# A change to a kernel

A Trainium2 kernel in raw Bass for eight cores. Each change is traced through the code before it is run; then its result is given, and at the end why.

## The inputs

From the reference program:

~~~python
kernel_name = 'mk_metaformer_d1_conv_nchw512_r2_3c65c9'
~~~

The reference program's inputs, by name, type and shape, before any split over the cores:

~~~text
x: float32 [8, 256, 32, 32]
L0_conv_wq: float32 [256, 256]
L0_conv_bq: float32 [256]
L0_conv_wk: float32 [256, 256]
L0_conv_bk: float32 [256]
L0_conv_wv: float32 [256, 256]
L0_conv_bv: float32 [256]
L0_conv_wo: float32 [256, 256]
L0_conv_bo: float32 [256]
L0_ffn_W_gate: float32 [256, 8]
L0_ffn_b_gate: float32 [8]
L0_ffn_W_thr: float32 [256, 1]
L0_ffn_b_thr: float32 [1]
L0_ffn_W_exp: float32 [8, 256, 256]
L0_ffn_b_exp: float32 [8, 256]
~~~

## The kernel

This version passes the check below. Parts that the changes do not touch are left out, as marked.

~~~python
from contextlib import ExitStack
import concourse.bass as bass
import concourse.mybir as mybir
from concourse.alu_op_type import AluOpType as ALU
F32 = mybir.dt.float32
F32R = mybir.dt.float32r
ACT = mybir.ActivationFunctionType
AX = mybir.AxisListType
CORES = 8
P = 128
C, SIDE = 256, 32
L = SIDE * SIDE
K2 = C // P
TILES = L // P
PAIRS = TILES // 2
HEADS, HD = 8, 32
E = 8
EPS_ATT = 1e-6
EPS_LN1 = 1e-6
EPS_LN2 = 1e-5
THRESHOLD = 0.25
NO_WEIGHT = 1e-30
GC = 10
WC = GC + E * C
CM = C + 2
STACK = 96
ROWS = E + 1
ACCS = 5
EXPERT_BANKS = 3
WARM_UP = 5
BRIDGE = 1
GATE_OPS = 8
GROUPS = [slice(0, GC + 2 * C)] + [slice(GC + 2 * g * C, GC + 2 * (g + 1) * C) for g in (1, 2, 3)]
PIECES = [(0, 0), (1, 0), (0, 1), (1, 1), (0, 2), (1, 2), (0, 3), (1, 3)]
DVE_PIECES = (0, 1, 2, 3, 4)
def need(engine, semaphore, count):
    if count > 0:
        engine.wait_ge(semaphore, count)
def real(t):
    return 0 <= t < TILES
def pair(p):
    return slice(2 * p, 2 * p + 2)
def half(i):
    return slice(i * P, (i + 1) * P)
def build(nc, x_cm, x_tm, wk, wq, wv, wo, b_kq, b_gate, b_value, w_gated, b_exp, out):
    ctx = ExitStack()
    with ctx:
        def sb(name, shape, dt=F32):
            return ctx.enter_context(nc.sbuf_tensor(name, shape, dt))
        def bank(name):
            return ctx.enter_context(nc.psum_tensor(name, [P, 512], F32))
        def sem(name):
            return ctx.enter_context(nc.semaphore(name))
        def f32(ap):
            return ap.bitcast(F32)
        ident = sb("ident", [P, P])
        ones = sb("ones", [P, P])
        mask = sb("mask", [P, K2, P])
        zeros = sb("zeros", [P, E])
# ... lines 60 to 79 left out
        be = sb("be", [STACK, C], F32R)
        x_in = sb("x_in", [P, PAIRS, K2, 2 * P])
        x_tok = sb("x_tok", [P, TILES, C])
        x_res = sb("x_res", [P, TILES, C])
        sums1 = sb("sums1", [P, TILES, 6])
        stats1 = sb("stats1", [P, TILES, 2])
        var1 = sb("var1", [P, TILES])
        rstd1 = sb("rstd1", [P, TILES])
        shift1 = sb("shift1", [P, TILES])
        mean1 = sb("mean1", [P, TILES])
        n1 = sb("n1", [P, TILES, C])
        k_e = sb("k_e", [P, TILES, C])
        k_o = sb("k_o", [P, TILES, C])
        k_acc = sb("k_acc", [P, 2, C])
        k_fold = sb("k_fold", [P, C])
        k_sum = sb("k_sum", [P, C])
        xk = sb("xk", [P, K2 * C])
        kv = sb("kv", [P, K2, P])
        mix = sb("mix", [P, K2, CM])
        q_t = sb("q_t", [P, TILES, C])
        q_e = sb("q_e", [P, TILES, C])
        q_o = sb("q_o", [P, TILES, C])
        q_dot = sb("q_dot", [P, 2, 2, C])
        den = sb("den", [P, TILES, HEADS])
        den_e = sb("den_e", [P, TILES, HEADS])
        z = sb("z", [P, TILES, HEADS])
        qz = sb("qz", [P, 2, 2, C])
        q_turn = sb("q_turn", [P, 2, 2, K2, P])
        x2 = sb("x2", [P, 4, C])
        square = sb("square", [P, C])
        power = sb("power", [P, 4])
        var2 = sb("var2", [P, 4])
        rstd2 = sb("rstd2", [P, 4])
        n2_hi = sb("n2_hi", [P, 2, K2, P], F32R)
        n2_lo = sb("n2_lo", [P, 2, K2, P], F32R)
        logit = sb("logit", [P, 2, E + 1])
        neg_max = sb("neg_max", [P, 2])
        thr_exp = sb("thr_exp", [P, 2])
# ... lines 118 to 124 left out
        w_stack = sb("w_stack", [P, 2, STACK], F32R)
        w_turn = sb("w_turn", [STACK, 2, P], F32R)
        acc = sb("acc", [P, 2, C])
        acc_last = sb("acc_last", [P, 2, C])
        scaled = sb("scaled", [P, 2, 2, C])
        scaled7 = sb("scaled7", [P, 2, C])
        b_term = sb("b_term", [P, 2, C])
        pair_sum = sb("pair_sum", [P, C])
        bias_sum = sb("bias_sum", [P, C])
        triple = sb("triple", [P, C])
        y = sb("y", [P, TILES, C])
        banks = [bank(f"bank{i}") for i in range(8)]
        k_banks = q_banks = banks[0:4]
        expert_banks = banks[0:EXPERT_BANKS]
        p_be = banks[3]
        turn_banks = banks[4:6]
        p_o, p_tq = banks[4], banks[5]
        p_xk, p_kv = banks[6], banks[7]
        mix_banks = (p_xk, p_kv)
        p_tn, p_g = banks[6], banks[7]
        G_EXP = GC + C + 2
        g_exp = p_g[:, G_EXP:G_EXP + E]
        g_sum = p_g[:, G_EXP + E:G_EXP + E + 1]
        chosen = p_g[:, G_EXP + 2 * E:G_EXP + 3 * E]
        w_sum = p_g[:, G_EXP + 3 * E:G_EXP + 3 * E + 1]
        def expert_bank(t, n):
            return expert_banks[(4 * t + n) % EXPERT_BANKS]
        def expert_columns(t, e):
            return expert_bank(t, (e - 1) // 2)[:, (e - 1) % 2 * C:((e - 1) % 2 + 1) * C]
        ld_w = [sem("ld_wk"), sem("ld_wq")]
        ld_wv, ld_wo, ld_bkq, ld_bog, ld_bv, ld_be = (
            sem(n) for n in ("ld_wv", "ld_wo", "ld_bkq", "ld_bog", "ld_bv", "ld_be"))
        ld_e = [sem(f"ld_e{g}") for g in range(len(GROUPS))]
        cm_loaded = [sem(f"cm_loaded{p}") for p in range(PAIRS)]
        tm_loaded = [sem(f"tm_loaded{p}") for p in range(PAIRS)]
        y_stored = sem("y_stored")
        const_set, ones_set = sem("const_set"), sem("ones_set")
        w_mean_done, w_set_in = sem("w_mean_done"), sem("w_set_in")
        wo_mean, wo_set, bo_mean_set = sem("wo_mean"), sem("wo_set"), sem("bo_mean_set")
# ... lines 164 to 169 left out
        keys_added, k_acc_step, k_fold_set = sem("keys_added"), sem("k_acc_step"), sem("k_fold_set")
        ksum_done, k_sum_set, xk_set, kv_done = sem("ksum_done"), sem("k_sum_set"), sem("xk_set"), sem("kv_done")
        kv_set, mix_done, mix_set = sem("kv_set"), sem("mix_done"), sem("mix_set")
        q_projected, q_t_set, q_exp_set, q_set = sem("q_projected"), sem("q_t_set"), sem("q_exp_set"), sem("q_set")
        q_dot_dve, q_dot_gp, den_set, den_e_set, z_set = (
            sem("q_dot_dve"), sem("q_dot_gp"), sem("den_set"), sem("den_e_set"), sem("z_set"))
# ... lines 176 to 186 left out
        CONSTS = 8 + P // HD
        def flat(ap):
            return ap.rearrange("p k l -> p (k l)")
        def heads(ap):
            return ap.rearrange("p t (h d) -> p (t h) d", h=HEADS)
        block = ctx.enter_context(nc.Block())
        @block.sync
        def _(sp):
            def load_image(p):
                sp.dma_start(x_in[:, p].rearrange("p k l -> p (k l)"), x_cm[p]).then_inc(cm_loaded[p], 16)
            def load_tokens(p):
                sp.dma_start(x_tok[:, pair(p)].rearrange("p t c -> p (t c)"), x_tm[p]).then_inc(tm_loaded[p], 16)
            def load_experts(g):
                at = GROUPS[g]
                width = at.stop - at.start
                sp.dma_start(we_raw[:, :, at], w_gated[:, 2 * at.start:2 * at.stop].rearrange("p (k c) -> p k c", c=width)
                             ).then_inc(ld_e[g], 16)
            def load_projection(n, m):
                sp.dma_start(wkq_t[:, n], m).then_inc(ld_w[n], 16)
# ... lines 206 to 231 left out
        def _(gp):
# ... lines 233 to 243 left out
            for h in range(P // HD):
                at = slice(h * HD, (h + 1) * HD)
                gp.memset(mask[at, :, at], 1.0).then_inc(const_set, 1)
            gp.wait_ge(const_set, CONSTS)
            def scale_input(p):
                gp.wait_ge(stats1_set, 2 * p + 2)
                gp.tensor_scalar(var1[:, pair(p)], stats1[:, pair(p), 1], EPS_LN1, 1.0, ALU.add, ALU.mult).then_inc(var1_set, 1)
                gp.wait_ge(var1_set, p + 1)
                gp.tensor_tensor(rstd1[:, pair(p)], var1[:, pair(p)], neg_half[:, 0:2], ALU.pow).then_inc(rstd1_set, 1)
                gp.wait_ge(rstd1_set, p + 1)
                for t in (2 * p, 2 * p + 1):
                    gp.tensor_scalar(shift1[:, t:t + 1], stats1[:, t, 0:1], rstd1[:, t:t + 1], -1.0,
                                     ALU.mult, ALU.mult).then_inc(shift1_set, 1)
            def add_up_keys(p):
                gp.wait_ge(k_set, p + 1)
                if p > 1:
                    gp.wait_ge(k_acc_step, p - 1)
                gp.tensor_tensor(k_acc[:, :], k_o[:, pair(0)] if p == 1 else k_acc[:, :], k_o[:, pair(p)],
                                 ALU.add).then_inc(k_acc_step, 1)
            def fold_keys():
                gp.wait_ge(k_acc_step, PAIRS - 1)
                gp.tensor_tensor(k_fold[:, :], k_acc[:, 0], k_acc[:, 1], ALU.add).then_inc(k_fold_set, 1)
            def add_bias(p):
                if p == 0:
                    gp.wait_ge(ld_bog, 16)
                gp.wait_ge(tm_loaded[p], 16)
                gp.tensor_tensor(x_res[:, pair(p)], x_tok[:, pair(p)], b_o.unsqueeze(1).to_broadcast([P, 2, C]),
                                 ALU.add).then_inc(x_res_set, 1)
            def experts_low(n):
                k, cols = PIECES[n][0], GROUPS[PIECES[n][1]]
                gp.wait_ge(we_hi_set, n + 1)
                gp.tensor_tensor(we_lo[:, k, cols], we_raw[:, k, cols], f32(we_hi[:, k, cols]),
                                 ALU.subtract).then_inc(we_lo_gp, 1)
            def dot_queries(p):
                gp.wait_ge(k_sum_set, 1)
                gp.wait_ge(q_set, p + 1)
                need(gp, den_set, p - 1)
                gp.tensor_tensor(q_dot[:, p % 2], q_o[:, pair(p)], k_sum[:, :].unsqueeze(1).to_broadcast([P, 2, C]),
                                 ALU.mult).then_inc(q_dot_gp, 1)
            def scale_queries(p):
                gp.wait_ge(z_set, p + 1)
                need(gp, q_turned, p - 1)
                gp.tensor_tensor(heads(qz[:, p % 2]), heads(q_o[:, pair(p)]),
                                 z[:, pair(p)].rearrange("p t h -> p (t h)").unsqueeze(2).to_broadcast([P, 2 * HEADS, HD]),
                                 ALU.mult).then_inc(qz_gp, 1)
            def scale_tokens(t):
                i = t % 4
                gp.wait_ge(power_set, t + 1)
                need(gp, w_scale_set, t - 3)
                gp.tensor_scalar(var2[:, i:i + 1], power[:, i:i + 1], 1.0 / C, EPS_LN2, ALU.mult, ALU.add).then_inc(rstd2_step, 1)
                gp.wait_ge(rstd2_step, 2 * t + 1)
                gp.tensor_tensor(rstd2[:, i:i + 1], var2[:, i:i + 1], neg_half[:, 0:1], ALU.pow).then_inc(rstd2_step, 1)
            def stack_weights(t):
                i, row = t % 2, w_row[:, t % 4]
                gp.wait_ge(w_set, t + 1)
                need(gp, w_turned, t - 1)
                gp.tensor_copy(w_stack[:, i, 0:ROWS], row).then_inc(w_stack_step, 1)
                gp.tensor_copy(w_stack[:, i, 64:64 + ROWS], row).then_inc(w_stack_step, 1)
                gp.wait_ge(w_stack_step, 3 * t + 1)
                gp.tensor_tensor(w_stack[:, i, 32:32 + ROWS], row, f32(w_stack[:, i, 0:ROWS]),
                                 ALU.subtract).then_inc(w_stack_step, 1)
            def add_pair(t):
                gp.wait_ge(scaled_set, 2 * t + 2)
                need(gp, bias_sum_set, t)
                gp.tensor_tensor(pair_sum[:, :], scaled[:, t % 2, 0], scaled[:, t % 2, 1], ALU.add).then_inc(pair_set, 1)
            def add_seventh(t):
                gp.wait_ge(scaled7_set, t + 1)
                gp.wait_ge(pair_set, t + 1)
                need(gp, triple_set, t)
                gp.tensor_tensor(bias_sum[:, :], pair_sum[:, :], scaled7[:, t % 2], ALU.add).then_inc(bias_sum_set, 1)
            def add_biases(t):
                gp.wait_ge(b_term_set, t + 1)
                gp.wait_ge(bias_sum_set, t + 1)
                need(gp, y_set, t)
                gp.tensor_tensor(triple[:, :], bias_sum[:, :], b_term[:, t % 2], ALU.add).then_inc(triple_set, 1)
            def finish(t):
                gp.wait_ge(acc_step, ACCS * (t + 1))
                gp.wait_ge(triple_set, t + 1)
                gp.tensor_tensor(y[:, t], acc[:, t % 2], triple[:, :], ALU.add).then_inc(y_set, 1)
            def step(s):
                if s > 0:
                    if real(s + 1):
                        scale_tokens(s + 1)
                    add_seventh(s - 1)
                stack_weights(s)
                if s == 1:
                    scale_queries(2)
                    dot_queries(3)
                if s == 3:
                    scale_queries(3)
                if s > 0:
                    add_biases(s - 1)
                    finish(s - 1)
                if s == 0:
                    add_bias(3)
                if s < TILES - 1:
                    add_pair(s)
            scale_input(0)
            scale_input(1)
            scale_input(2)
            scale_input(3)
            add_up_keys(1)
            add_up_keys(2)
            add_up_keys(3)
            fold_keys()
            add_bias(0)
            experts_low(5)
            experts_low(6)
            experts_low(7)
            dot_queries(1)
            add_bias(1)
            scale_queries(1)
            scale_tokens(0)
            scale_tokens(1)
            add_bias(2)
            dot_queries(2)
            for s in range(TILES):
                step(s)
        @block.scalar
        def _(act):
            act.dma_start(b_v[:, :], b_value).then_inc(ld_bv, 16)
            def biases_in(n):
                act.wait_ge(ld_bkq, 16)
                at = slice(n * C, (n + 1) * C)
                act.activation(b_kq1[:, at], b_raw[:, at], ACT.Identity, bias=1.0).then_inc(bias_set, 1)
            def output_weights():
                act.wait_ge(ld_wo, 16)
                act.wait_ge(const_set, CONSTS)
                for k in range(K2):
                    act.activation(wo_c[:, k, 0:C], wo_raw[:, k], ACT.Copy, scale=-1.0 / C,
                                   accum_out=wo_c[:, k, C:C + 1]).then_inc(wo_mean, 1)
                for k in range(K2):
                    act.wait_ge(wo_mean, k + 1)
                    act.activation(wo_c[:, k, 0:C], wo_raw[:, k], ACT.Identity, bias=wo_c[:, k, C:C + 1]).then_inc(wo_set, 1)
            def output_bias():
                act.wait_ge(ld_bog, 16)
                act.activation(bo_copy[:, :], b_o, ACT.Copy, scale=1.0 / C, accum_out=bo_mean[:, :]).then_inc(bo_mean_set, 1)
            def biases_high():
                act.wait_ge(ld_be, 16)
                act.activation(be_top[:, :], be_raw[:, :], ACT.Copy).then_inc(be_hi_set, 1)
                act.activation(be[0:64, :], be_raw[0:64, :], ACT.Copy).then_inc(be_hi_set, 1)
            def experts_high(n):
                k, g = PIECES[n]
                act.wait_ge(ld_e[g], 16)
                act.activation(we_hi[:, k, GROUPS[g]], we_raw[:, k, GROUPS[g]], ACT.Copy).then_inc(we_hi_set, 1)
            def normalise(p):
                act.wait_ge(shift1_set, 2 * p + 2)
                for t in (2 * p, 2 * p + 1):
                    act.activation(n1[:, t], x_tok[:, t], ACT.Identity, bias=shift1[:, t:t + 1],
                                   scale=rstd1[:, t:t + 1]).then_inc(n1_set, 1)
            def keys_exp(p):
                if p == 0:
                    act.wait_ge(const_set, CONSTS)
                act.wait_ge(k_t_set, 2 * p + 2)
                act.activation(flat(k_e[:, pair(p)]), k_banks[p][:, :], ACT.Exp, bias=neg_one[:, :]).then_inc(k_exp_set, 1)
            def queries_exp(p):
                act.wait_ge(q_t_set, 2 * p + 2)
                act.activation(flat(q_e[:, pair(p)]), q_banks[p][:, :] if p < 2 else flat(q_t[:, pair(p)]), ACT.Exp,
                               bias=neg_one[:, :]).then_inc(q_exp_set, 1)
            def key_sums_out():
                act.wait_ge(ksum_done, 1)
                act.activation(k_sum[:, :], p_tq[:, 0:C], ACT.Copy).then_inc(k_sum_set, 1)
            def products_out():
                act.wait_ge(keys_added, PAIRS)
                act.activation(xk[:, :], p_xk[:, :], ACT.Copy).then_inc(xk_set, 1)
            def mix_out():
                for d in range(K2):
                    act.wait_ge(mix_done, d + 1)
                    act.activation(mix[:, d], mix_banks[d][:, 0:CM], ACT.Copy).then_inc(mix_set, 1)
            def queries_out(p):
                act.wait_ge(q_turned, p + 1)
                need(act, attended, 2 * (p - 1))
                act.activation(q_turn[:, p % 2].rearrange("p t k l -> p (t k l)"), p_tq[:, :], ACT.Copy).then_inc(q_turn_set, 1)
            def token_power(t):
                i = t % 4
                act.wait_ge(x2_set, 2 * t + 1)
                need(act, rstd2_step, 2 * (t - 4) + 1)
                act.activation(square[:, :], x2[:, i], ACT.Square, accum_out=power[:, i:i + 1]).then_inc(power_set, 1)
            def tokens_high(t):
                act.wait_ge(n_turned, t + 1)
                need(act, experts_done, 4 * (t - 1))
                act.activation(flat(n2_hi[:, t % 2]), p_tn[:, 0:C], ACT.Copy).then_inc(n2_hi_set, 1)
            def gate_exp(t):
                i = t % 2
                act.wait_ge(gate_step, GATE_OPS * t + 1)
                act.activation(thr_exp[:, i:i + 1], logit[:, i, E:E + 1], ACT.Exp, scale=-1.0).then_inc(thr_exp_set, 1)
                act.wait_ge(gate_step, GATE_OPS * t + 2)
                act.activation(g_exp, logit[:, i, 0:E], ACT.Exp, bias=neg_max[:, i:i + 1],
                               accum_out=g_sum).then_inc(g_exp_set, 1)
            def scale_pair(t):
                i = t % 2
                act.wait_ge(experts_done, 4 * t + 2)
                act.wait_ge(w_scale_set, t + 1)
                need(act, pair_set, t - 1)
                act.activation(scaled[:, i, 0], expert_columns(t, 3), ACT.Copy, scale=w_scale[:, i, 3:4]).then_inc(scaled_set, 1)
                act.activation(scaled[:, i, 1], expert_columns(t, 4), ACT.Copy, scale=w_scale[:, i, 4:5]).then_inc(scaled_set, 1)
            def scale_seventh(t):
                i = t % 2
                act.wait_ge(experts_done, 4 * t + 4)
                need(act, bias_sum_set, t - 1)
                act.activation(scaled7[:, i], expert_columns(t, 7), ACT.Copy, scale=w_scale[:, i, 7:8]).then_inc(scaled7_set, 1)
            def weights_out(t):
                act.wait_ge(w_turned, t + 1)
                need(act, be_done, t - 1)
                to_turn = p_tq if t == TILES - 1 else p_be
                act.activation(w_turn[:, t % 2], to_turn[0:STACK, 0:P], ACT.Copy).then_inc(w_turn_set, 1)
            def bias_out(t):
                act.wait_ge(be_done, t + 1)
                need(act, triple_set, t - 1)
                act.activation(b_term[:, t % 2], p_be[:, 0:C], ACT.Copy).then_inc(b_term_set, 1)
            def step(s):
                gate_exp(s)
                if s > 0:
                    scale_seventh(s - 1)
                if real(s + 1):
                    tokens_high(s + 1)
                if s % 2 == 0 and real(s + 2):
                    queries_out(s // 2 + 1)
                if s < TILES - 1:
                    scale_pair(s)
                if s > 0:
                    bias_out(s - 1)
                if real(s + 2):
                    token_power(s + 2)
                weights_out(s)
            biases_in(0)
            keys_exp(0)
            normalise(0)
            biases_in(1)
            normalise(1)
            keys_exp(1)
            normalise(2)
            keys_exp(2)
            experts_high(0)
            normalise(3)
            keys_exp(3)
            experts_high(1)
            experts_high(2)
            output_bias()
            queries_exp(0)
            output_weights()
            experts_high(3)
            key_sums_out()
            products_out()
            experts_high(4)
            experts_high(5)
            experts_high(6)
            queries_exp(1)
            experts_high(7)
            biases_high()
            queries_out(0)
            mix_out()
            queries_exp(2)
            token_power(0)
            tokens_high(0)
            token_power(1)
            queries_exp(3)
            for s in range(TILES):
                step(s)
        @block.vector
        def _(dve):
            def weights_in(n):
                dve.wait_ge(w_mean_done, n + 1)
                for k in range(K2):
                    dve.tensor_tensor(kq_w[n][:, k], turn_banks[n][:, 0:C], wkq_t[:, n, k], ALU.add).then_inc(w_set_in, 1)
            def biases_low():
                dve.wait_ge(be_hi_set, 1)
                dve.tensor_tensor(be[64:STACK, :], be_raw[64:STACK, :], f32(be_top[64:STACK, :]),
                                  ALU.subtract).then_inc(be_set, 1)
            def experts_low(n):
                k, cols = PIECES[n][0], GROUPS[PIECES[n][1]]
                dve.wait_ge(we_hi_set, n + 1)
                dve.tensor_tensor(we_lo[:, k, cols], we_raw[:, k, cols], f32(we_hi[:, k, cols]),
                                  ALU.subtract).then_inc(we_lo_dve, 1)
            def input_stats(p):
                dve.wait_ge(tm_loaded[p], 16)
                for t in (2 * p, 2 * p + 1):
                    dve.bn_stats(sums1[:, t], x_tok[:, t]).then_inc(sums1_set, 1)
                for t in (2 * p, 2 * p + 1):
                    dve.wait_ge(sums1_set, t + 1)
                    dve.bn_aggr(stats1[:, t], sums1[:, t]).then_inc(stats1_set, 1)
            def input_means():
                dve.wait_ge(bo_mean_set, 1)
                dve.wait_ge(stats1_set, TILES)
                dve.tensor_scalar(mean1[:, :], stats1[:, :, 0], bo_mean[:, :], None, ALU.add).then_inc(mean1_set, 1)
            def keys_out(p):
                if p == 0:
                    dve.wait_ge(bias_set, 1)
                dve.wait_ge(k_projected, 2 * p + 2)
                dve.wait_ge(rstd1_set, p + 1)
                for i in range(2):
                    t, at = 2 * p + i, slice(i * C, (i + 1) * C)
                    dve.scalar_tensor_tensor(k_banks[p][:, at], k_banks[p][:, at], rstd1[:, t:t + 1], b_kq1[:, 0:C],
                                             ALU.mult, ALU.add).then_inc(k_t_set, 1)
            def keys_map(p):
                dve.wait_ge(k_exp_set, p + 1)
                dve.scalar_tensor_tensor(flat(k_o[:, pair(p)]), flat(k_e[:, pair(p)]), 1.0, k_banks[p][:, :],
                                         ALU.min, ALU.max).then_inc(k_set, 1)
            def queries_in(p):
                if p == 0:
                    dve.wait_ge(bias_set, 2)
                dve.wait_ge(q_projected, 2 * p + 2)
                for i in range(2):
                    t, at = 2 * p + i, slice(i * C, (i + 1) * C)
                    dve.scalar_tensor_tensor(q_banks[p][:, at] if p < 2 else q_t[:, t], q_banks[p][:, at], rstd1[:, t:t + 1],
                                             b_kq1[:, C:2 * C], ALU.mult, ALU.add).then_inc(q_t_set, 1)
            def queries_map(p):
                dve.wait_ge(q_exp_set, p + 1)
                dve.scalar_tensor_tensor(flat(q_o[:, pair(p)]), flat(q_e[:, pair(p)]), 1.0,
                                         q_banks[p][:, :] if p < 2 else flat(q_t[:, pair(p)]),
                                         ALU.min, ALU.max).then_inc(q_set, 1)
            def dot_queries(p):
                dve.wait_ge(k_sum_set, 1)
                dve.wait_ge(q_set, p + 1)
                dve.tensor_tensor(q_dot[:, p % 2], q_o[:, pair(p)], k_sum[:, :].unsqueeze(1).to_broadcast([P, 2, C]),
                                  ALU.mult).then_inc(q_dot_dve, 1)
            def denominator_sums(p):
                if p == 0:
                    dve.wait_ge(q_dot_dve, 1)
                else:
                    dve.wait_ge(q_dot_gp, p)
                dve.tensor_reduce(den[:, pair(p)].rearrange("p t h -> p (t h)"), heads(q_dot[:, p % 2]), AX.X,
                                  ALU.add).then_inc(den_set, 1)
            def invert_denominators(p):
                dve.wait_ge(den_set, p + 1)
                dve.tensor_scalar(den_e[:, pair(p)], den[:, pair(p)], EPS_ATT, None, ALU.add).then_inc(den_e_set, 1)
                dve.wait_ge(den_e_set, p + 1)
                dve.reciprocal(z[:, pair(p)], den_e[:, pair(p)]).then_inc(z_set, 1)
            def scale_queries(p):
                dve.wait_ge(z_set, p + 1)
                dve.tensor_tensor(heads(qz[:, p % 2]), heads(q_o[:, pair(p)]),
                                  z[:, pair(p)].rearrange("p t h -> p (t h)").unsqueeze(2).to_broadcast([P, 2 * HEADS, HD]),
                                  ALU.mult).then_inc(qz_dve, 1)
            def mask_kv():
                dve.wait_ge(kv_done, 1)
                dve.wait_ge(const_set, CONSTS)
                dve.tensor_tensor(flat(kv[:, :, :]), p_kv[:, 0:C], flat(mask[:, :, :]), ALU.mult).then_inc(kv_set, 1)
            def residual(t):
                dve.wait_ge(attended, t + 1)
                dve.wait_ge(x_res_set, t // 2 + 1)
                if t == 0:
                    dve.wait_ge(mean1_set, 1)
                need(dve, n_turned, t - 3)
                need(dve, w_stack_step, 3 * (t - 3))
                need(dve, power_set, t - 3)
                dve.scalar_tensor_tensor(x2[:, t % 4], p_o[:, 0:C], mean1[:, t:t + 1], x_res[:, t],
                                         ALU.subtract, ALU.add).then_inc(x2_set, 1)
                dve.tensor_tensor(w_row[:, t % 4, E:ROWS], mean1[:, t:t + 1], p_o[:, C:C + 1], ALU.subtract).then_inc(x2_set, 1)
            def tokens_low(t):
                dve.wait_ge(n2_hi_set, t + 1)
                dve.tensor_tensor(flat(n2_lo[:, t % 2]), p_tn[:, 0:C], f32(flat(n2_hi[:, t % 2])),
                                  ALU.subtract).then_inc(n2_lo_set, 1)
            def gate_logits(t):
                i = t % 2
                if t == 0:
                    dve.wait_ge(ld_bog, 16)
                dve.wait_ge(gated, t + 1)
                dve.wait_ge(rstd2_step, 2 * t + 2)
                dve.scalar_tensor_tensor(logit[:, i], p_g[:, 0:E + 1], rstd2[:, t % 4:t % 4 + 1], b_g,
                                         ALU.mult, ALU.add).then_inc(gate_step, 1)
                dve.wait_ge(gate_step, GATE_OPS * t + 1)
                dve.tensor_reduce(neg_max[:, i:i + 1], logit[:, i, 0:E], AX.X, ALU.max, negate=True).then_inc(gate_step, 1)
            def gate_choice(t):
                i = t % 2
                at = slice(i, i + 1)
                dve.wait_ge(thr_exp_set, t + 1)
                dve.tensor_scalar(thr_den[:, at], thr_exp[:, at], 1.0, 1.0 / THRESHOLD, ALU.add, ALU.mult).then_inc(gate_step, 1)
                dve.wait_ge(gate_step, GATE_OPS * t + 3)
                dve.reciprocal(thr_inv[:, at], thr_den[:, at]).then_inc(gate_step, 1)
                dve.wait_ge(gate_step, GATE_OPS * t + 4)
                dve.wait_ge(g_exp_set, t + 1)
                dve.tensor_tensor(cut[:, at], g_sum, thr_inv[:, at], ALU.mult).then_inc(gate_step, 1)
                dve.wait_ge(gate_step, GATE_OPS * t + 5)
                dve.scalar_tensor_tensor(chosen, g_exp, cut[:, at], zeros[:, :], ALU.subtract, ALU.max,
                                         accum_out=w_sum).then_inc(gate_step, 1)
                dve.wait_ge(gate_step, GATE_OPS * t + 6)
                dve.tensor_scalar(w_top[:, at], w_sum, NO_WEIGHT, None, ALU.max).then_inc(gate_step, 1)
                dve.wait_ge(gate_step, GATE_OPS * t + 7)
                dve.reciprocal(w_inv[:, at], w_top[:, at]).then_inc(gate_step, 1)
                dve.wait_ge(gate_step, GATE_OPS * t + 8)
                need(dve, scaled7_set, t - 1)
                dve.tensor_scalar(w_scale[:, i], chosen, w_inv[:, at], rstd2[:, t % 4:t % 4 + 1],
                                  ALU.mult, ALU.mult).then_inc(w_scale_set, 1)
                dve.tensor_scalar(w_row[:, t % 4, 0:E], chosen, w_inv[:, at], None, ALU.mult).then_inc(w_set, 1)
            def add(t, e, base=None):
                i = t % 2
                psum = p_g[:, GC:GC + C]
                if e:
                    psum = expert_columns(t, e)
                    dve.wait_ge(acc_step, ACCS * t + (e if e < 3 else e - 2))
                    dve.wait_ge(experts_done, 4 * t + (e - 1) // 2 + 1)
                else:
                    dve.wait_ge(w_scale_set, t + 1)
                    need(dve, y_set, t - 1)
                dve.scalar_tensor_tensor(acc[:, i], psum, w_scale[:, i, e:e + 1], acc[:, i] if base is None else base,
                                         ALU.mult, ALU.add).then_inc(acc_step, 1)
            def step(s):
                gate_choice(s)
                add(s, 0, x2[:, s % 4])
                if s > 0:
                    add(s, 1)
                if real(s + 1):
                    tokens_low(s + 1)
                if s == 0:
                    add(s, 1)
                add(s, 2)
                if s == 0:
                    queries_map(3)
                add(s, 5)
                if s == 0:
                    denominator_sums(2)
                    invert_denominators(2)
                if s == 2:
                    denominator_sums(3)
                    invert_denominators(3)
                if real(s + 2):
                    residual(s + 2)
                if real(s + 1):
                    gate_logits(s + 1)
                add(s, 6)
            def last_step_of_all():
                t, i = TILES - 1, (TILES - 1) % 2
                even, odd = acc_last[:, 0], acc_last[:, 1]
                gate_choice(t)
                def add_last(e, chain, base):
                    if e > 1:
                        dve.wait_ge(last_step, e - 1)
                    if e:
                        dve.wait_ge(experts_done, 4 * t + (e - 1) // 2 + 1)
                    dve.scalar_tensor_tensor(chain, expert_columns(t, e) if e else p_g[:, GC:GC + C], w_scale[:, i, e:e + 1],
                                             base, ALU.mult, ALU.add).then_inc(last_step, 1)
                dve.wait_ge(w_scale_set, t + 1)
                add_last(0, even, x2[:, t % 4])
                dve.wait_ge(experts_done, 4 * t + 1)
                dve.tensor_scalar(odd, expert_columns(t, 1), w_scale[:, i, 1:2], None, ALU.mult).then_inc(last_step, 1)
                add_last(2, even, even)
                add_last(3, odd, odd)
                add_last(4, even, even)
                add_last(5, odd, odd)
                add_last(6, even, even)
                dve.wait_ge(last_step, 6)
                dve.wait_ge(be_done, TILES)
                dve.tensor_tensor(odd, p_o[:, 0:C], odd, ALU.add).then_inc(last_step, 1)
                dve.wait_ge(last_step, 8)
                dve.tensor_tensor(even, even, odd, ALU.add).then_inc(last_step, 1)
                dve.wait_ge(last_step, 9)
                dve.wait_ge(experts_done, 4 * t + 4)
                dve.scalar_tensor_tensor(y[:, t], expert_columns(t, 7), w_scale[:, i, 7:8], even,
                                         ALU.mult, ALU.add).then_inc(last_step, 1)
            dve.memset(cen_n[:, :], -1.0 / C).then_inc(ones_set, 1)
            dve.memset(ones[:, :], 1.0).then_inc(ones_set, 1)
            weights_in(0)
            input_stats(0)
# ... lines 697 to 700 left out
            keys_out(1)
            keys_out(2)
            input_stats(3)
            keys_map(1)
            weights_in(1)
            keys_map(2)
            keys_out(3)
            keys_map(3)
            queries_in(0)
            experts_low(0)
            queries_map(0)
            experts_low(1)
            experts_low(2)
            input_means()
            dot_queries(0)
            denominator_sums(0)
            invert_denominators(0)
            scale_queries(0)
            queries_in(1)
            mask_kv()
            queries_map(1)
            experts_low(3)
            queries_in(2)
            denominator_sums(1)
            invert_denominators(1)
            residual(0)
            experts_low(4)
            queries_map(2)
            tokens_low(0)
            queries_in(3)
            residual(1)
            biases_low()
            gate_logits(0)
            for s in range(TILES - 1):
                step(s)
            last_step_of_all()
        @block.tensor
        def _(pe):
            def product(to, terms, first=True, last=True):
                for n, (a, b) in enumerate(terms):
                    m = pe.matmul(to, a, b, start=first and n == 0, stop=last and n == len(terms) - 1)
                return m
            def parts(a, b):
                return [(a[k], b[k]) for k in range(K2)]
            def chunks(buf, at):
                return [buf[:, k, at] for k in range(K2)]
            def warm_up(n):
                for _ in range(n):
                    pe.matmul(p_kv[:, 0:P], cen_n[:, :], cen_n[:, :], start=True, stop=True)
            def weight_means(n):
                pe.wait_ge(ld_w[n], 16)
                product(turn_banks[n][:, 0:C], [(cen_n[:, :], wkq_t[:, n, k]) for k in range(K2)]).then_inc(w_mean_done, 1)
            def project(t, n, to, signal):
                p, i = t // 2, t % 2
                product(to[:, i * C:(i + 1) * C], [(x_in[:, p, k, half(i)], kq_w[n][:, k]) for k in range(K2)]).then_inc(signal, 1)
            def project_keys(p):
                if p == 0:
                    pe.wait_ge(w_set_in, K2)
                pe.wait_ge(cm_loaded[p], 16)
                for t in (2 * p, 2 * p + 1):
                    project(t, 0, k_banks[p], k_projected)
            def project_queries(p, tiles=2, at=0):
                if p == 0:
                    pe.wait_ge(w_set_in, 2 * K2)
                pe.wait_ge(k_set, p + 1)
                for t in range(2 * p + at, 2 * p + at + tiles):
                    project(t, 1, q_banks[p], q_projected)
            def add_keys(p):
                pe.wait_ge(n1_set, 2 * p + 2)
                pe.wait_ge(k_set, p + 1)
                for t in (2 * p, 2 * p + 1):
                    for c in range(K2):
                        last = pe.matmul(p_xk[:, c * C:(c + 1) * C], n1[:, t, half(c)], k_o[:, t],
                                         start=t == 0 and c == 0, stop=t == TILES - 1, skip_group_check=True)
                last.then_inc(keys_added, 1)
            def sum_keys():
                pe.wait_ge(k_fold_set, 1)
                pe.wait_ge(ones_set, 2)
                pe.matmul(p_tq[:, 0:C], ones[:, :], k_fold[:, :], start=True, stop=True).then_inc(ksum_done, 1)
            def form_kv():
                pe.wait_ge(xk_set, 1)
                pe.wait_ge(ld_wv, 16)
                for v in range(K2):
                    for c in range(K2):
                        pe.matmul(p_kv[:, half(v)], wv_t[:, c, half(v)], xk[:, c * C + v * P:c * C + (v + 1) * P],
                                  start=v == 0 and c == 0, stop=False, skip_group_check=True)
            def value_bias():
                pe.wait_ge(k_sum_set, 1)
                pe.wait_ge(ld_bv, 16)
                for v in range(K2):
                    last = pe.matmul(p_kv[:, half(v)], b_v[:, half(v)], k_sum[0:1, half(v)], start=False, stop=True,
                                     skip_group_check=True)
                last.then_inc(kv_done, 1)
            def form_mix():
                pe.wait_ge(kv_set, 1)
                pe.wait_ge(wo_set, K2)
                for d, to in enumerate(mix_banks):
                    pe.matmul(to[:, 0:CM], kv[:, d], wo_c[:, d], start=True, stop=True).then_inc(mix_done, 1)
            def turn_queries(p):
                if p == 0:
                    pe.wait_ge(qz_dve, 1)
                    pe.wait_ge(w_set_in, 2 * K2)
                    pe.wait_ge(const_set, 2)
                else:
                    pe.wait_ge(qz_gp, p)
                need(pe, q_turn_set, p)
                for i in range(2):
                    for k in range(K2):
                        last = pe.transpose(p_tq[:, (i * K2 + k) * P:(i * K2 + k + 1) * P], qz[:, p % 2, i, half(k)], ident[:, :])
                last.then_inc(q_turned, 1)
            def attend(t):
                p, i = t // 2, t % 2
                pe.wait_ge(q_turn_set, p + 1)
                if t == 0:
                    pe.wait_ge(mix_set, K2)
                need(pe, x2_set, 2 * t)
                product(p_o[:, 0:CM], [(q_turn[:, p % 2, i, k], mix[:, k]) for k in range(K2)]).then_inc(attended, 1)
            def turn_tokens(t):
                pe.wait_ge(x2_set, 2 * t + 1)
                if t == 0:
                    pe.wait_ge(mix_set, 1)
                need(pe, n2_lo_set, t)
                for k in range(K2):
                    last = pe.transpose(p_tn[:, half(k)], x2[:, t % 4, half(k)], ident[:, :])
                last.then_inc(n_turned, 1)
            def weight_columns(t, to, at, width):
                i, cols, all_tokens = t % 2, slice(at, at + width), slice(0, P)
                high, low = chunks(n2_hi[:, i], all_tokens), chunks(n2_lo[:, i], all_tokens)
                w_hi, w_lo = chunks(we_hi, cols), chunks(we_lo, cols)
                product(to, parts(high, w_hi) + parts(high, w_lo), last=False)
                pe.wait_ge(n2_lo_set, t + 1)
                return product(to, parts(low, w_hi), first=False)
            def split_ready(g):
                done = range(1 + max(n for n in range(len(PIECES)) if PIECES[n][1] == g))
                pe.wait_ge(we_lo_dve, len([n for n in done if n in DVE_PIECES]))
                need(pe, we_lo_gp, len([n for n in done if n not in DVE_PIECES]))
            def gate(t):
                if t == 0:
                    split_ready(0)
                    pe.wait_ge(mix_set, K2)
                pe.wait_ge(n2_hi_set, t + 1)
                need(pe, acc_step, ACCS * (t - 1) + 1)
                need(pe, w_set, t)
                weight_columns(t, p_g[:, 0:GC + C], 0, GC + C).then_inc(gated, 1)
            def bank_free(t, n):
                use = 4 * t + n - EXPERT_BANKS
                if use < 0 and n < 2:
                    pe.wait_ge(q_set, n + 1)
                elif use < 0:
                    pe.wait_ge(q_t_set, 2 * (n + 1))
                elif use % 4 == 0 and use // 4 == TILES - 1:
                    pe.wait_ge(last_step, 3)
                elif use % 4 == 1:
                    pe.wait_ge(scaled_set, 2 * (use // 4) + 2)
                elif use % 4 == 3:
                    pe.wait_ge(scaled7_set, use // 4 + 1)
                elif use % 4 == 0:
                    pe.wait_ge(acc_step, ACCS * (use // 4) + 3)
                else:
                    pe.wait_ge(acc_step, ACCS * (use // 4) + 5)
            def experts(t, n):
                if t == 0:
                    split_ready(min(n + 1, 3))
                bank_free(t, n)
                width = 2 * C if n < 3 else C
                weight_columns(t, expert_bank(t, n)[:, 0:width], GC + (2 * n + 1) * C, width).then_inc(experts_done, 1)
            def turn_weights_out(t):
                pe.wait_ge(w_stack_step, 3 * t + 3)
                if t == 0:
                    pe.wait_ge(q_t_set, TILES)
                if t < TILES - 1:
                    need(pe, b_term_set, t)
                    pe.transpose(p_be[0:STACK, 0:P], f32(w_stack[:, t % 2]), ident[:, :]).then_inc(w_turned, 1)
                else:
                    pe.wait_ge(q_turn_set, PAIRS)
                    pe.transpose(p_tq[0:STACK, 0:P], f32(w_stack[:, t % 2]), ident[:, :]).then_inc(w_turned, 1)
            def expert_biases(t):
                if t == 0:
                    pe.wait_ge(be_hi_set, 2)
                    pe.wait_ge(be_set, 1)
                pe.wait_ge(w_turn_set, t + 1)
                if t == TILES - 1:
                    pe.wait_ge(x2_set, 2 * TILES)
                pe.matmul((p_o if t == TILES - 1 else p_be)[:, 0:C], w_turn[:, t % 2], be[:, :], start=True, stop=True).then_inc(be_done, 1)
            def step(s):
                experts(s, 0)
                experts(s, 1)
                if real(s + 1):
                    turn_tokens(s + 1)
                if s % 2 == 0 and real(s + 2):
                    turn_queries(s // 2 + 1)
                if s > 0:
                    expert_biases(s - 1)
                experts(s, 2)
                if real(s + 2):
                    attend(s + 2)
                turn_weights_out(s)
                if real(s + 1):
                    gate(s + 1)
                experts(s, 3)
            def last_step_of_all():
                s = TILES - 1
                experts(s, 0)
                experts(s, 1)
                expert_biases(s - 1)
                turn_weights_out(s)
                experts(s, 2)
                expert_biases(s)
                experts(s, 3)
            pe.wait_ge(ones_set, 1)
            warm_up(WARM_UP)
            weight_means(0)
            warm_up(BRIDGE)
            project_keys(0)
            project_keys(1)
            project_keys(2)
            project_keys(3)
            weight_means(1)
            add_keys(0)
            add_keys(1)
            project_queries(0)
            add_keys(2)
            add_keys(3)
            sum_keys()
            project_queries(1)
            form_kv()
            value_bias()
            project_queries(2)
            turn_queries(0)
            form_mix()
            project_queries(3, 1)
            attend(0)
            project_queries(3, 1, 1)
            turn_tokens(0)
            attend(1)
            gate(0)
            for s in range(TILES - 1):
                step(s)
            last_step_of_all()
def kernel(**inputs):
    import numpy as _np
    import concourse.bacc as _bacc
    from concourse import mybir as _mybir
    from concourse.bass_utils import run_bass_kernel_spmd as _run
    def given(name):
        return _np.asarray(inputs[name])
    def fold(a):
        return _np.ascontiguousarray(a.reshape(K2, P, a.shape[-1]).transpose(1, 0, 2))
    nc = _bacc.Bacc("TRN2", target_bir_lowering=False, num_devices=CORES)
    x = given("x").reshape(CORES, C, L)
    x_cm = x.reshape(CORES, K2, P, PAIRS, 2 * P).transpose(0, 3, 2, 1, 4).reshape(CORES, PAIRS, P, K2 * 2 * P)
    x_tm = x.transpose(0, 2, 1).reshape(CORES, PAIRS, 2, P, C).transpose(0, 1, 3, 2, 4).reshape(CORES, PAIRS, P, 2 * C)
    x_cm, x_tm = _np.ascontiguousarray(x_cm), _np.ascontiguousarray(x_tm)
    def spread(*names):
        rows = _np.concatenate([given(name) for name in names])
        return _np.ascontiguousarray(_np.broadcast_to(rows, (P, rows.size)))
# ... lines 957 to 961 left out
    stacked = _np.zeros((STACK, C), b_exp.dtype)
    for at in (0, 32, 64):
        stacked[at:at + E] = b_exp
        stacked[at + E] = 1.0
    shared = {
        "wk": fold(given("L0_conv_wk").T),
# ... lines 968 to 977 left out
    args = [nc.dram_tensor(f"in_{name}", a.shape, _mybir.dt.from_np(a.dtype), kind="ExternalInput").ap()
            for name, a in first.items()]
    args.append(nc.dram_tensor("out_x", (TILES, P, C), _mybir.dt.float32, kind="ExternalOutput").ap())
# ... lines 981 to 987 left out
~~~

## The check

Each version is built for the chip and then run in the instruction-level simulator with its race detector on. The run must end, and the outputs must be finite and agree with the reference within bounds. A version can fail by a data race, a semaphore race, a deadlock, NaN or inf, wrong values, a read of memory that it has not written, or a refusal by the build. The simulator fills memory that was never written with NaN and refuses most reads of bytes that still belong to an earlier tile.

## Change 1, to the kernel above

~~~diff
--- before.py
+++ after.py
@@ -32,7 +32,7 @@
 GATE_OPS = 8
 GROUPS = [slice(0, GC + 2 * C)] + [slice(GC + 2 * g * C, GC + 2 * (g + 1) * C) for g in (1, 2, 3)]
 PIECES = [(0, 0), (1, 0), (0, 1), (1, 1), (0, 2), (1, 2), (0, 3), (1, 3)]
-DVE_PIECES = (0, 1, 2, 3, 4)
+DVE_PIECES = (0, 1, 2, 3, 4, 5, 6, 7)
 def need(engine, semaphore, count):
     if count > 0:
         engine.wait_ge(semaphore, count)
@@ -96,7 +96,6 @@
         xk = sb("xk", [P, K2 * C])
         kv = sb("kv", [P, K2, P])
         mix = sb("mix", [P, K2, CM])
-        q_t = sb("q_t", [P, TILES, C])
         q_e = sb("q_e", [P, TILES, C])
         q_o = sb("q_o", [P, TILES, C])
         q_dot = sb("q_dot", [P, 2, 2, C])
@@ -140,8 +139,9 @@
         turn_banks = banks[4:6]
         p_o, p_tq = banks[4], banks[5]
         p_xk, p_kv = banks[6], banks[7]
-        mix_banks = (p_xk, p_kv)
         p_tn, p_g = banks[6], banks[7]
+        p_ksum = banks[6][:, C:2 * C]
+        mix_banks = (p_o, p_kv)
         G_EXP = GC + C + 2
         g_exp = p_g[:, G_EXP:G_EXP + E]
         g_sum = p_g[:, G_EXP + E:G_EXP + E + 1]
@@ -347,9 +347,6 @@
             add_up_keys(3)
             fold_keys()
             add_bias(0)
-            experts_low(5)
-            experts_low(6)
-            experts_low(7)
             dot_queries(1)
             add_bias(1)
             scale_queries(1)
@@ -398,11 +395,11 @@
                 act.activation(flat(k_e[:, pair(p)]), k_banks[p][:, :], ACT.Exp, bias=neg_one[:, :]).then_inc(k_exp_set, 1)
             def queries_exp(p):
                 act.wait_ge(q_t_set, 2 * p + 2)
-                act.activation(flat(q_e[:, pair(p)]), q_banks[p][:, :] if p < 2 else flat(q_t[:, pair(p)]), ACT.Exp,
+                act.activation(flat(q_e[:, pair(p)]), q_banks[p][:, :], ACT.Exp,
                                bias=neg_one[:, :]).then_inc(q_exp_set, 1)
             def key_sums_out():
                 act.wait_ge(ksum_done, 1)
-                act.activation(k_sum[:, :], p_tq[:, 0:C], ACT.Copy).then_inc(k_sum_set, 1)
+                act.activation(k_sum[:, :], p_ksum, ACT.Copy).then_inc(k_sum_set, 1)
             def products_out():
                 act.wait_ge(keys_added, PAIRS)
                 act.activation(xk[:, :], p_xk[:, :], ACT.Copy).then_inc(xk_set, 1)
@@ -483,8 +480,8 @@
             queries_exp(0)
             output_weights()
             experts_high(3)
+            products_out()
             key_sums_out()
-            products_out()
             experts_high(4)
             experts_high(5)
             experts_high(6)
@@ -545,17 +542,17 @@
                 dve.wait_ge(q_projected, 2 * p + 2)
                 for i in range(2):
                     t, at = 2 * p + i, slice(i * C, (i + 1) * C)
-                    dve.scalar_tensor_tensor(q_banks[p][:, at] if p < 2 else q_t[:, t], q_banks[p][:, at], rstd1[:, t:t + 1],
+                    dve.scalar_tensor_tensor(q_banks[p][:, at], q_banks[p][:, at], rstd1[:, t:t + 1],
                                              b_kq1[:, C:2 * C], ALU.mult, ALU.add).then_inc(q_t_set, 1)
             def queries_map(p):
                 dve.wait_ge(q_exp_set, p + 1)
                 dve.scalar_tensor_tensor(flat(q_o[:, pair(p)]), flat(q_e[:, pair(p)]), 1.0,
-                                         q_banks[p][:, :] if p < 2 else flat(q_t[:, pair(p)]),
+                                         q_banks[p][:, :],
                                          ALU.min, ALU.max).then_inc(q_set, 1)
             def dot_queries(p):
-                dve.wait_ge(k_sum_set, 1)
                 dve.wait_ge(q_set, p + 1)
-                dve.tensor_tensor(q_dot[:, p % 2], q_o[:, pair(p)], k_sum[:, :].unsqueeze(1).to_broadcast([P, 2, C]),
+                dve.wait_ge(ksum_done, 1)
+                dve.tensor_tensor(q_dot[:, p % 2], q_o[:, pair(p)], p_ksum.unsqueeze(1).to_broadcast([P, 2, C]),
                                   ALU.mult).then_inc(q_dot_dve, 1)
             def denominator_sums(p):
                 if p == 0:
@@ -721,14 +718,17 @@
             queries_map(1)
             experts_low(3)
             queries_in(2)
+            experts_low(4)
+            queries_map(2)
+            experts_low(5)
             denominator_sums(1)
             invert_denominators(1)
             residual(0)
-            experts_low(4)
-            queries_map(2)
+            queries_in(3)
             tokens_low(0)
-            queries_in(3)
+            experts_low(6)
             residual(1)
+            experts_low(7)
             biases_low()
             gate_logits(0)
             for s in range(TILES - 1):
@@ -776,7 +776,8 @@
             def sum_keys():
                 pe.wait_ge(k_fold_set, 1)
                 pe.wait_ge(ones_set, 2)
-                pe.matmul(p_tq[:, 0:C], ones[:, :], k_fold[:, :], start=True, stop=True).then_inc(ksum_done, 1)
+                pe.wait_ge(xk_set, 1)
+                pe.matmul(p_ksum, ones[:, :], k_fold[:, :], start=True, stop=True).then_inc(ksum_done, 1)
             def form_kv():
                 pe.wait_ge(xk_set, 1)
                 pe.wait_ge(ld_wv, 16)
@@ -844,10 +845,8 @@
                 weight_columns(t, p_g[:, 0:GC + C], 0, GC + C).then_inc(gated, 1)
             def bank_free(t, n):
                 use = 4 * t + n - EXPERT_BANKS
-                if use < 0 and n < 2:
+                if use < 0:
                     pe.wait_ge(q_set, n + 1)
-                elif use < 0:
-                    pe.wait_ge(q_t_set, 2 * (n + 1))
                 elif use % 4 == 0 and use // 4 == TILES - 1:
                     pe.wait_ge(last_step, 3)
                 elif use % 4 == 1:
@@ -867,7 +866,7 @@
             def turn_weights_out(t):
                 pe.wait_ge(w_stack_step, 3 * t + 3)
                 if t == 0:
-                    pe.wait_ge(q_t_set, TILES)
+                    pe.wait_ge(q_set, PAIRS)
                 if t < TILES - 1:
                     need(pe, b_term_set, t)
                     pe.transpose(p_be[0:STACK, 0:P], f32(w_stack[:, t % 2]), ident[:, :]).then_inc(w_turned, 1)
@@ -921,8 +920,9 @@
             project_queries(0)
             add_keys(2)
             add_keys(3)
+            project_queries(1, 1)
             sum_keys()
-            project_queries(1)
+            project_queries(1, 1, 1)
             form_kv()
             value_bias()
             project_queries(2)
~~~

### Trace

1. The hunks in order:
 - `DVE_PIECES` becomes all eight pieces (`split_ready` counts).
 - The `q_t` buffer is removed.
 - `mix_banks` becomes `(p_o, p_kv)`, banks 4 and 7. `p_ksum` is columns 256:512 of bank 6.
 - GpSimd loses `experts_low(5..7)`.
 - ACT: `queries_exp` always reads `q_banks[p]`, `key_sums_out` reads `p_ksum`, and `products_out` moves ahead of it.
 - DVE: `queries_in` and `queries_map` stay in PSUM for every p. `dot_queries` reads `p_ksum` after `ksum_done`. The prologue is reordered and gains `experts_low(5..7)`.
 - PE: `sum_keys` waits for `xk_set` and writes `p_ksum`. `bank_free` and `turn_weights_out` wait on `q_set`. `project_queries(1)` is split around `sum_keys`.

2. Pieces. `split_ready(0)` needs `we_lo_dve` 2, and groups 1, 2, 3 need 4, 6, 8. `need(pe, we_lo_gp, 0)` emits nothing, so removing the GpSimd increments leaves no unmet wait. DVE issues pieces 0 to 7 in ascending order, so each count names the right pieces. The last, `experts_low(7)`, waits for `we_hi_set` 8. ACT reaches that before `biases_high`, and needs only `q_t_set` 4 (`queries_in(1)`) before it. The counts agree.

3. `q_t` removed. Its printed uses are `queries_in`, `queries_exp` and `queries_map`, all rewritten. For p = 2 the DVE runs in place on bank 2, then `queries_exp(2)` waits for `q_t_set` 6 and `queries_map(2)` for `q_exp_set` 3. `queries_map` has `q_e` in SBUF and one PSUM tensor, within the PSUM page's limit of one PSUM tensor input per VectorE instruction. The fp32 PSUM write in `queries_in` is legal. Lines 60 to 79 and 118 to 124 are left out; nothing is assumed of them.

4. Bank release. Banks 2 and 3 are now held until `queries_map`.
 - `bank_free(0,2)`: use = 0+2-3 = -1, so `q_set` 3, met by `queries_map(2)` in the DVE prologue.
 - `bank_free(0,3)`: use = 0, so `acc_step` 3, as before.
 - `turn_weights_out(0)` writes `p_be`, bank 3, after `q_set` 4. `queries_map(3)` sits in DVE step 0 after `add(0,2)`, which needs only `experts_done` 1 from PE, and `tokens_low(1)`, which needs `turn_tokens(1)`. Both PE items precede `turn_weights_out(0)`.
 - `q_exp_set` 4 comes from ACT before its loop.
 No cycle, and bank 3 has no reader left when the transpose writes it.

5. Can the prologue lock up?
 - PE `sum_keys` needs `k_fold_set` (GpSimd, from `k_set` 4) and `xk_set`. ACT `products_out` needs `keys_added` 4 from `add_keys(3)`, earlier on PE. Before it ACT needs `q_t_set` 2, from `project_queries(0)`.
 - `value_bias` needs `k_sum_set`; `key_sums_out` directly follows `products_out`.
 - DVE `queries_in(1)` needs `q_projected` 4, from the second half projected after `sum_keys`.
 - DVE `queries_map(2)` now precedes `residual(0)`. It needs ACT `queries_exp(2)`, after `mix_out`, after `form_mix`; that needs `kv_set` from `mask_kv`, earlier on DVE, and `turn_queries(0)` needs `qz_dve` 1, also earlier.
 - `denominator_sums(1)` needs `q_dot_gp` 1: GpSimd waits only for `k_sum_set` and `q_set` 2 there.
 - `queries_in(3)` needs `q_projected` 8, which PE reaches after `attend(0)`; that needs `mix_set` 2.
 - `tokens_low(0)` needs `turn_tokens(0)` with `x2_set` 1, given by `residual(0)`. `residual(1)` needs `attend(1)`, after `x2_set` 2.
 Each wait is met by something earlier on its engine.

6. Mix in bank 4. Its previous use is `turn_banks[0]`, read by `weights_in(0)`; PE waited for `w_set_in` 2 in `project_keys(0)`. `attend(0)` overwrites `p_o` after `mix_set` 2, so ACT has copied both mixes. `gate(0)` overwrites bank 7 after the same count. This placement is ordered.

7. Writing bank 6. `sum_keys` uses `start=True`, which by the PSUM page clears the bits of the whole bank, not data. The `p_xk` sums have finished and been copied, since PE waited for `xk_set`. Later `turn_tokens(0)` writes columns 0:256 of bank 6. ACT's reader is ordered by `k_sum_set` in `value_bias`. DVE's reader is ordered by `qz_dve` 1: `scale_queries(0)` waits for `z_set`, back to `den_set`, back to `q_dot_dve`. PE therefore meets no live reader.

8. Reading bank 6. Is anything ordering the two readers?
 - ACT: `act.wait_ge(ksum_done, 1)` then `act.activation(k_sum[:, :], p_ksum, ACT.Copy)`.
 - DVE: `dve.wait_ge(q_set, p + 1)`, `dve.wait_ge(ksum_done, 1)`, then a `tensor_tensor` whose second input is `p_ksum`.
 Both span 128 partitions of the same columns. The old DVE line waited for `k_sum_set` and read SBUF; that wait is gone.

9. Do other waits separate them by accident? DVE before `dot_queries(0)` needs `we_hi_set` 3, `bo_mean_set` and `stats1_set` 8, all produced before `key_sums_out`. None depends on `k_sum_set`. ACT waits for nothing produced by `dot_queries(0)` before its copy. The single increment of `ksum_done` releases both, and both engines can already be waiting there. The reads can overlap on every quadrant of bank 6.

10. Is a read against a read harmless? The bytes do not change, so an address-only view finds no conflict. The PSUM page states the contrary for banks: two engines on one bank and quadrant collide, ScalarE read with VectorE read included, giving wrong data and `PSUM_COLLISION`. Comparable printed pairs are kept apart: `tokens_low` waits for `n2_hi_set`, and expert columns 3, 4 and 7, read by ACT in ordinary steps, lie in banks other than those of the columns DVE adds. The printed lines do not show whether the race detector counts pairs of reads.

11. Remaining operands. `p_ksum.unsqueeze(1).to_broadcast([P, 2, C])` keeps the partition on dim 0, and its values are written by `sum_keys` before `ksum_done`. GpSimd `dot_queries` still uses the SBUF copy `k_sum`, so it does not touch PSUM. `project_queries(1, 1)` covers tile 2 and `(1, 1, 1)` tile 3, so `q_projected` still reaches 4.

12. Weighing. Deadlock, stale data, counts and space close. What stays open is the unordered pair of reads of bank 6 by `key_sums_out` and `dot_queries(0)`, released by the same increment. It is a bank conflict by the chip's rule, met before any output. The forecast is a data race of the bank-conflict kind, with real doubt because a detector that considers only pairs with a write would let the version through.

Verdict before the run: it fails with a data race (chance of passing: 45 in 100).

### Result

The version failed with a data race.

~~~text
PsumBankConflict: PSUM bank conflict (core 0): Activation READ(bank6) and the earlier DVE READ(bank6) both use PSUM bank 6, partitions 0-31, and nothing orders them: the earlier instruction is DVE instruction #42 and engine Activation is only synchronized with DVE instructions through #36.
Prior Instruction I-680 : DVE TensorTensor wait:S[ksum_done]>=1 out=[dt.float32@q_dot_set:[[1024, 128], [1, 512]]] in=[dt.float32@q_o_set:[[2048, 128], [1, 512]], dt.float32@bank6_set+256:[[512, 128], [0, 2], [1, 256]]] op=AluOpType.mult  update:S[q_dot_dve]++1
Current Instruction I-401 : ACT Activation wait:S[ksum_done]>=1 out=[dt.float32@k_sum_set:[[256, 128], [1, 256]]] in=[dt.float32@bank6_set+256:[[512, 128], [1, 256]], 0, 1, 0] func=ActivationFunctionType.Copy  update:S[k_sum_set]++1
~~~

## Trying a fix

Step 8 found this fault: DVE instruction #42, I-680 of `dot_queries(0)`, and ACT's I-401 of `key_sums_out` read bank 6 after `ksum_done`, with ACT synchronized only through #36. The repair must order the reads while leaving DVE's operand in PSUM; waiting for `k_sum_set` does so.

~~~diff
--- before.py
+++ after.py
@@ -552,5 +552,5 @@
             def dot_queries(p):
                 dve.wait_ge(q_set, p + 1)
-                dve.wait_ge(ksum_done, 1)
+                dve.wait_ge(k_sum_set, 1)
                 dve.tensor_tensor(q_dot[:, p % 2], q_o[:, pair(p)], p_ksum.unsqueeze(1).to_broadcast([P, 2, C]),
                                   ALU.mult).then_inc(q_dot_dve, 1)
~~~

The ACT copy increments `k_sum_set` on completion, and that copy itself waited for `ksum_done`, so DVE reads finished sums after ACT has left bank 6. Nothing ACT waits for before the copy comes from `dot_queries(0)` or later, so no cycle forms, and no count or size changes. A second fault may have been hidden in the longer hold on banks 2 and 3 or the mix in bank 4, but their printed waits order every access. Chance of passing: 90 in 100.

The patched version passed the check.

The run confirms that the wait for `k_sum_set` clears the report and that no second fault in the simulated run was hidden behind it; the patched version was not run on a chip. The patch cures the fault. It gives up the overlap of DVE's read with ACT's copy, which was the conflict itself, and keeps DVE's operand in PSUM. The longer hold on banks 2 and 3 and the mix in bank 4 passed only together with the rest.

## Why change 1 failed

The deciding rule comes from the message and the PSUM page: accesses by two engines to one bank and quadrant need an order, reads against reads included. In the first kernel, `dot_queries` waited for `k_sum_set` and read `k_sum` in SBUF, while only ACT read the sums in PSUM.

On a chip the results could be wrong when the reads overlap: the PSUM page measured ScalarE read with VectorE read on trn2 as raising `PSUM_COLLISION` in 20 of 20 executes, with mostly wrong data. This kernel on a chip: not run.

The trace in hindsight. The forecast before the first run was right. Steps 8 to 10 decided it.

Step 2 is false: "needs only `q_t_set` 4". Before `experts_high(7)` ACT also waits for `keys_added` 4 and `ksum_done` 1, among others.

Step 10 is false: columns 3, 4 and 7 "lie in banks other than those of the columns DVE adds". With `(4 * t + n) % EXPERT_BANKS`, column 7 (n = 3) shares the bank of columns 1 and 2 (n = 0). In ordinary steps `bank_free` separates them in time, by `acc_step` 5t + 3.

The result settles step 10's doubt: the checker does count two reads. The patched version passed, which bears out steps 4 to 7 on the other waits as far as the simulator goes.

To carry over. When an operand moves from an SBUF copy to the PSUM bank that another engine is copying, check that the two engines' reads of that bank are ordered; a shared wait on the matmul's semaphore does not order them.
